# Reordering the last chunk's layer steps against the previous chunk's normalisation on the Scalar and Vector engines, with simpler group ranges

A Trainium2 kernel in raw Bass, reviewed for correctness before it was run.

## The reference

~~~python
import numpy as np
import jax
import jax.numpy as jnp
def _softmax(x, axis=-1):
    return jax.nn.softmax(x, axis=axis)
def _gelu(x):
    return jax.nn.gelu(x, approximate=True)
def _silu(x):
    return jax.nn.silu(x)
def _sigmoid(x):
    return jax.nn.sigmoid(x)
def _layernorm(x, axis=-1, eps=1e-05):
    m = jnp.mean(x, axis=axis, keepdims=True)
    v = jnp.var(x, axis=axis, keepdims=True)
    return (x - m) / jnp.sqrt(v + eps)
def _scatter_add(tgt, idx, src, axis=0):
    return tgt.at[idx].add(src)
def _segment_sum(src, seg, n):
    return jax.ops.segment_sum(src, seg, n)
kernel_name = 'mk_adj_resnorm_d1_adj_r2_ec4b5b'
def setup_inputs(seed: int=0):
    np.random.seed(seed)
    _w = jnp.asarray
    def _rec_inputs():
        import jax
        import jax.numpy as jnp
        _gk = jax.random.key(seed)
        x = -0.0005207 + 1.001 * jax.random.normal(jax.random.fold_in(_gk, 1), (4096, 128), jnp.float32)
        _a = jax.random.bernoulli(jax.random.fold_in(_gk, 2), 0.00195312, (4096, 4096))
        _a = jnp.logical_or(_a, jnp.swapaxes(_a, -1, -2))
        _a = jnp.logical_or(_a, jnp.eye(4096, dtype=bool))
        _af = _a.astype(jnp.float32)
        _af = _af * jax.random.uniform(jax.random.fold_in(_gk, 3), (4096, 4096), jnp.float32, 0.05, 1)
        adj = _af
        return (x, adj)
    x, adj = _rec_inputs()
    def _L0_gnn_setup():
        import jax, jax.numpy as jnp
        import numpy as np
        N = 4096
        D = 128
        L = 3
        def _cxin_conv(x, a, eps, W, b):
            ax = a @ x
            h = ax + (1.0 + eps[0]) * ax
            for i in range(L):
                h = jax.nn.relu(h @ W[i].T + b[i])
            return h
        key = jax.random.key(seed)
        ks = jax.random.split(key, 8)
        s = 1.0 / np.sqrt(D)
        return {'x1': jax.random.normal(ks[0], (N, D), jnp.float32), 'x2': jax.random.normal(ks[1], (N, D), jnp.float32), 'G1': jax.random.uniform(ks[2], (N, N), jnp.float32), 'G2': jax.random.uniform(ks[3], (N, N), jnp.float32), 'eps1': jnp.zeros((1,), jnp.float32), 'eps2': jnp.zeros((1,), jnp.float32), 'W1': jax.random.normal(ks[4], (L, D, D), jnp.float32) * s, 'b1': jnp.zeros((L, D), jnp.float32), 'W2': jax.random.normal(ks[5], (L, D, D), jnp.float32) * s, 'b2': jnp.zeros((L, D), jnp.float32), 'Wm': jax.random.normal(ks[6], (D, 2 * D), jnp.float32) * (1.0 / np.sqrt(2 * D)), 'bm': jnp.zeros((D,), jnp.float32)}
    _L0_gnn_all = _L0_gnn_setup()
    _L0_gnn_in = {k: v for k, v in _L0_gnn_all.items() if k in ('x2', 'eps1', 'eps2', 'W1', 'b1', 'W2', 'b2', 'Wm', 'bm')}
    del _L0_gnn_all
    return {'x': x, 'adj': adj, 'L0_gnn_x2': _L0_gnn_in['x2'], 'L0_gnn_eps1': _L0_gnn_in['eps1'], 'L0_gnn_eps2': _L0_gnn_in['eps2'], 'L0_gnn_W1': _L0_gnn_in['W1'], 'L0_gnn_b1': _L0_gnn_in['b1'], 'L0_gnn_W2': _L0_gnn_in['W2'], 'L0_gnn_b2': _L0_gnn_in['b2'], 'L0_gnn_Wm': _L0_gnn_in['Wm'], 'L0_gnn_bm': _L0_gnn_in['bm']}
def reference(x, adj, L0_gnn_x2, L0_gnn_eps1, L0_gnn_eps2, L0_gnn_W1, L0_gnn_b1, L0_gnn_W2, L0_gnn_b2, L0_gnn_Wm, L0_gnn_bm):
    import jax
    import jax.numpy as jnp
    def _L0_gnn_ref(x1, x2, G1, G2, eps1, eps2, W1, b1, W2, b2, Wm, bm):
        import jax, jax.numpy as jnp
        import numpy as np
        N = 4096
        D = 128
        L = 3
        def _cxin_conv(x, a, eps, W, b):
            ax = a @ x
            h = ax + (1.0 + eps[0]) * ax
            for i in range(L):
                h = jax.nn.relu(h @ W[i].T + b[i])
            return h
        out1 = _cxin_conv(x1, G1, eps1, W1, b1)
        out2 = _cxin_conv(x2, G2, eps2, W2, b2)
        merged = jnp.concatenate((out1, out2), axis=1)
        return merged @ Wm.T + bm
    x = _layernorm(x + _L0_gnn_ref(x, L0_gnn_x2, adj, adj, L0_gnn_eps1, L0_gnn_eps2, L0_gnn_W1, L0_gnn_b1, L0_gnn_W2, L0_gnn_b2, L0_gnn_Wm, L0_gnn_bm), axis=-1)
    return x
_drawn_inputs = setup_inputs
def setup_inputs(seed=0):
    import zlib
    import numpy as np
    out = dict(_drawn_inputs(seed))
    spreads = {'L0_gnn_b1': (0.0, 0.1), 'L0_gnn_b2': (0.0, 0.1), 'L0_gnn_bm': (0.0, 0.1)}
    factors = {}
    for name, (base, spread) in spreads.items():
        noise = np.random.default_rng([zlib.crc32(name.encode()), seed]).standard_normal(out[name].shape)
        drawn = base * np.exp(spread * noise) if base else spread * noise
        out[name] = jnp.asarray(drawn.astype(out[name].dtype))
    for name, factor in factors.items():
        out[name] = (out[name] * factor).astype(out[name].dtype)
    return out
~~~

## The kernel before

This version passed the check below.

~~~python
import concourse.bass as bass
from concourse import mybir
from contextlib import ExitStack
P = 128
def graph_layer_kernel(nc, xs, adj, eps, w1, b1, w2, b2, wm, bm, out):
    F32, F32R, BF16 = mybir.dt.float32, mybir.dt.float32r, mybir.dt.bfloat16
    ALU, ACT = mybir.AluOpType, mybir.ActivationFunctionType
    CHUNKS, GROUPS, _, _ = adj.shape
    _, N, D = xs.shape
    TILES = N // P
    GK = TILES // GROUPS
    CT = TILES // CHUNKS
    CW = CT * P
    HT = CT // 2
    HW = HT * P
    LAYERS = w1.shape[1]
    RAW, SPLIT = 4, 8
    LAST = CHUNKS - 1
    EPS = 1e-5
    WARM = 9
    out_tiles = out.rearrange("(p t) d -> p t d", p=P)
    out_chunks = out.rearrange("(p c t) d -> c p t d", p=P, t=CT)
    x_tiles = xs.rearrange("b (p t) d -> p b t d", p=P)
    ctx = ExitStack()
    with ctx:
        def sb(name, shape, dt=F32):
            return ctx.enter_context(nc.sbuf_tensor(name, shape, dt))
        def pb(name, shape):
            return ctx.enter_context(nc.psum_tensor(name, shape, F32))
        def sem(name):
            return ctx.enter_context(nc.semaphore(name))
        a_raw = sb("a_raw", [P, RAW, GK * CW])
        a_hi = sb("a_hi", [P, SPLIT, GK * CW], F32R)
        a_lo = sb("a_lo", [P, SPLIT, GK * CW], F32R)
        x_raw = sb("x_raw", [P, 2, TILES, D])
        x_hi = sb("x_hi", [P, 2, TILES, D], F32R)
        x_lo = sb("x_lo", [P, 2, TILES, D], F32R)
        w_raw = sb("w_raw", [P, 2 * LAYERS + 2, D])
        w_hi = sb("w_hi", [P, 2 * LAYERS, D], F32R)
        w_lo = sb("w_lo", [P, 2 * LAYERS, D], F32R)
        wm_parts = sb("wm_parts", [P, 2, 2, D], F32R)
        bias = sb("bias", [P, 2, LAYERS])
        eps_in = sb("eps_in", [P, 2])
        two_eps = sb("two_eps", [P, 2])
        bm_all = sb("bm_all", [P, D])
        var_eps = sb("var_eps", [P, 1])
        table_warm = sb("table_warm", [P, 1])
        pe_warm = sb("pe_warm", [P, CW], BF16)
        h = sb("h", [P, 2, CW])
        h_hi = sb("h_hi", [P, 2, CW], F32R)
        h_lo = sb("h_lo", [P, 2, CW], F32R)
        y = sb("y", [P, CT, D])
        y_out = sb("y_out", [P, CT, D])
        stats = sb("stats", [P, CT, 6])
        mean_var = sb("mean_var", [P, CT, 2])
        std = sb("std", [P, CT])
        rstd = sb("rstd", [P, CT])
        ps_ax = [pb(f"ps_ax{b}", [P, CW]) for b in range(2)]
        ps_z = [pb(f"ps_z{b}", [P, CW]) for b in range(2)]
        ps_m = pb("ps_m", [P, CT, 2, D])
        ps_ax_end = [pb(f"ps_ax_end{b}", [P, CW]) for b in range(2)]
        ps_m_end = ps_ax[0]
        x_landed = [sem(f"x_landed{g}") for g in range(GROUPS)]
        tile_landed = [sem(f"tile_landed{s}") for s in range(RAW * GK)]
        raw_landed = [sem(f"raw_landed{s}") for s in range(RAW)]
        w_landed = sem("w_landed")
        small_landed = sem("small_landed")
        bm_landed = sem("bm_landed")
        stored = sem("stored")
        last_stored = sem("last_stored")
        x_hi_ready = sem("x_hi_ready")
        x_lo_ready = sem("x_lo_ready")
        x_res_ready = sem("x_res_ready")
        w_hi_ready = sem("w_hi_ready")
        w_lo_ready = sem("w_lo_ready")
        const_ready = sem("const_ready")
        two_eps_ready = sem("two_eps_ready")
        pe_warm_ready = sem("pe_warm_ready")
        hi_ready = sem("hi_ready")
        lo_ready = sem("lo_ready")
        group_used = sem("group_used")
        ax_done = sem("ax_done")
        z_done = sem("z_done")
        h_ready = sem("h_ready")
        h_hi_ready = sem("h_hi_ready")
        h_lo_ready = sem("h_lo_ready")
        m_done = sem("m_done")
        y_hi_done = sem("y_hi_done")
        y_ready = sem("y_ready")
        stats_done = sem("stats_done")
        var_done = sem("var_done")
        std_done = sem("std_done")
        rstd_done = sem("rstd_done")
        y_out_ready = sem("y_out_ready")
        end_ax_ready = sem("end_ax_ready")
        end_h_ready = [sem(f"end_h_ready{u}") for u in range(HT)]
        end_z_done = [sem(f"end_z_done{u}") for u in range(HT)]
        def end_cols(u):
            return slice(HW + u * P, HW + (u + 1) * P)
        def split_count(c, g):
            return c * GROUPS + (TILES - GROUPS + g + 1)
        block = ctx.enter_context(nc.Block())
        @block.sync
        def _(sp):
            for g in range(GROUPS):
                tiles = slice(g * GK, (g + 1) * GK)
                sp.dma_start(x_raw[:, :, tiles, :], x_tiles[:, :, tiles, :]).then_inc(x_landed[g], 16)
                if g >= RAW:
                    sp.wait_ge(lo_ready, (g - RAW + 1) * GK)
                for k in range(GK):
                    sp.dma_start(a_raw[:, g % RAW, k * CW:(k + 1) * CW],
                                 adj[0, g, :, k * CW:(k + 1) * CW]).then_inc(tile_landed[g % RAW * GK + k], 16)
            with sp.Fori(1, LAST) as c:
                for g in range(GROUPS):
                    sp.wait_ge(lo_ready, split_count(c, g - RAW))
                    sp.dma_start(a_raw[:, g % RAW], adj[bass.ds(c, 1), g].rearrange("o p n -> p (o n)")).then_inc(raw_landed[g % RAW], 16)
            for g in range(GROUPS):
                sp.wait_ge(lo_ready, split_count(LAST, g - RAW))
                sp.dma_start(a_raw[:, g % RAW], adj[LAST, g]).then_inc(raw_landed[g % RAW], 16)
            for half in range(2):
                sp.wait_ge(y_out_ready, LAST + half + 1)
                tiles = slice(half * HT, (half + 1) * HT)
                sp.dma_start(out_chunks[LAST, :, tiles, :], y_out[:, tiles, :]).then_inc(last_stored, 16)
            sp.wait_ge(stored, 16 * LAST)
            sp.wait_ge(last_stored, 32)
        @block.gpsimd
        def _(pool):
            pool.wait_ge(x_hi_ready, 2)
            pool.dma_start(w_raw[:, 0:LAYERS], w1).then_inc(w_landed, 16)
            pool.dma_start(w_raw[:, LAYERS:2 * LAYERS], w2).then_inc(w_landed, 16)
            pool.dma_start(w_raw[:, 2 * LAYERS:], wm).then_inc(w_landed, 16)
            pool.dma_start(bias[:, 0], b1).then_inc(small_landed, 16)
            pool.dma_start(bias[:, 1], b2).then_inc(small_landed, 16)
            pool.dma_start(eps_in[:], eps[None, :].broadcast_to([P, 2])).then_inc(small_landed, 16)
            pool.dma_start(bm_all[:], bm[None, :].broadcast_to([P, D])).then_inc(bm_landed, 16)
            pool.wait_ge(bm_landed, 16)
            for c in range(CHUNKS):
                pool.wait_ge(x_lo_ready, (c + 1) * CT // GK)
                rows = x_raw[:, 0, c * CT:(c + 1) * CT, :]
                nc.gpsimd.tensor_tensor(rows, rows, bm_all[:, None, :].broadcast_to([P, CT, D]),
                                        ALU.add).then_inc(x_res_ready, 1)
            with pool.Fori(0, LAST) as c:
                pool.wait_ge(y_out_ready, c + 1)
                pool.dma_start(out_chunks[bass.ds(c, 1)].rearrange("o p t d -> p (o t d)"),
                               y_out[:].rearrange("p t d -> p (t d)")).then_inc(stored, 16)
        @block.scalar
        def _(act):
            def split_hi(c, g):
                act.wait_ge(raw_landed[g % RAW], (c * (GROUPS // RAW) + (g // RAW + 1 - GROUPS // RAW)) * 16)
                act.wait_ge(group_used, c * GROUPS + (g - SPLIT + 1))
                nc.scalar.activation(a_hi[:, g % SPLIT], a_raw[:, g % RAW], ACT.Copy).then_inc(hi_ready, 1)
            def ax_hi(s, last_group, w):
                for b in range(2):
                    if b == 0:
                        act.wait_ge(ax_done, s + 1)
                    else:
                        act.wait_ge(group_used, last_group)
                    nc.scalar.activation(h_hi[:, b, 0:w], ps_ax[b][:, 0:w], ACT.Copy,
                                         scale=two_eps[:, b:b + 1]).then_inc(h_hi_ready, 1)
            def relu(s, l, w):
                for b in range(2):
                    act.wait_ge(z_done, s * (2 * LAYERS) + (2 * l + b + 1))
                    nc.scalar.activation(h[:, b, 0:w], ps_z[b][:, 0:w], ACT.Relu,
                                         bias=bias[:, b, l:l + 1]).then_inc(h_ready, 1)
            def std_dev(s, tiles):
                act.wait_ge(var_done, s + 1)
                nc.scalar.activation(std[:, tiles], mean_var[:, tiles, 1], ACT.Sqrt,
                                     bias=var_eps[:]).then_inc(std_done, 1)
            act.wait_ge(const_ready, 1)
            nc.scalar.activation(table_warm[:], var_eps[:], ACT.Sqrt)
            for g in range(GROUPS):
                tiles = slice(g * GK, (g + 1) * GK)
                act.wait_ge(x_landed[g], 16)
                nc.scalar.activation(x_hi[:, :, tiles, :], x_raw[:, :, tiles, :], ACT.Copy).then_inc(x_hi_ready, 1)
                for k in range(GK):
                    act.wait_ge(tile_landed[g % RAW * GK + k], (g // RAW + 1) * 16)
                    if g >= SPLIT and k == 0:
                        act.wait_ge(group_used, g - SPLIT + 1)
                    cols = slice(k * CW, (k + 1) * CW)
                    nc.scalar.activation(a_hi[:, g % SPLIT, cols], a_raw[:, g % RAW, cols],
                                         ACT.Copy).then_inc(hi_ready, 1)
                if g == GROUPS - 2:
                    act.wait_ge(w_landed, 48)
                    nc.scalar.activation(w_hi[:], w_raw[:, 0:2 * LAYERS], ACT.Copy)
                    nc.scalar.activation(wm_parts[:, :, 0, :], w_raw[:, 2 * LAYERS:], ACT.Copy).then_inc(w_hi_ready, 1)
                    act.wait_ge(small_landed, 48)
                    act.wait_ge(two_eps_ready, 1)
            with act.Fori(1, LAST) as c:
                split_hi(c, 0)
                split_hi(c, 1)
                ax_hi(c - 1, c * GROUPS, CW)
                for l in range(LAYERS):
                    split_hi(c, 2 * l + 2)
                    split_hi(c, 2 * l + 3)
                    relu(c - 1, l, CW)
                for g in range(2 * LAYERS + 2, 2 * LAYERS + 7):
                    split_hi(c, g)
                std_dev(c - 1, slice(0, CT))
                for g in range(2 * LAYERS + 7, GROUPS):
                    split_hi(c, g)
            split_hi(LAST, 0)
            split_hi(LAST, 1)
            ax_hi(LAST - 1, LAST * GROUPS, CW)
            for l in range(LAYERS):
                for g in range(4 * l + 2, 4 * l + 6) if l else (2, 3):
                    split_hi(LAST, g - 2 * bool(l))
                relu(LAST - 1, l, CW)
            for g in range(4 * LAYERS, GROUPS - 2):
                split_hi(LAST, g)
            act.wait_ge(m_done, LAST)
            ax_hi(LAST, LAST * GROUPS + GROUPS // 2, HW)
            split_hi(LAST, GROUPS - 2)
            split_hi(LAST, GROUPS - 1)
            relu(LAST, 0, HW)
            std_dev(LAST - 1, slice(0, CT))
            for l in range(1, LAYERS):
                relu(LAST, l, HW)
            for b in range(2):
                if b == 0:
                    std_dev(LAST, slice(0, HT))
                for l in range(LAYERS):
                    act.wait_ge(end_z_done[0], b * LAYERS + l + 1)
                    nc.scalar.activation(h[:, b, end_cols(0)], ps_z[0][:, 0:P], ACT.Relu,
                                         bias=bias[:, b, l:l + 1]).then_inc(end_h_ready[0], 1)
            std_dev(LAST + 1, slice(HT, CT))
        @block.vector
        def _(dve):
            def split_lo(c, g):
                dve.wait_ge(hi_ready, split_count(c, g))
                nc.vector.tensor_tensor(a_lo[:, g % SPLIT], a_raw[:, g % RAW], a_hi[:, g % SPLIT].bitcast(F32),
                                        ALU.subtract).then_inc(lo_ready, 1)
            def ax_lo(s, w):
                for b in range(2):
                    dve.wait_ge(h_hi_ready, s * (2 * LAYERS + 2) + (b + 1))
                    nc.vector.scalar_tensor_tensor(out=h_lo[:, b, 0:w], in0=ps_ax[b][:, 0:w],
                                                   scalar=two_eps[:, b:b + 1], in1=h_hi[:, b, 0:w].bitcast(F32),
                                                   op0=ALU.mult, op1=ALU.subtract).then_inc(h_lo_ready, 1)
            def split_h(s, l, w):
                for b in range(2):
                    n = 2 * l + b + 1
                    dve.wait_ge(h_ready, s * (2 * LAYERS) + n)
                    nc.vector.tensor_copy(h_hi[:, b, 0:w], h[:, b, 0:w]).then_inc(h_hi_ready, 1)
                    dve.wait_ge(h_hi_ready, s * (2 * LAYERS + 2) + (2 + n))
                    nc.vector.tensor_tensor(h_lo[:, b, 0:w], h[:, b, 0:w], h_hi[:, b, 0:w].bitcast(F32),
                                            ALU.subtract).then_inc(h_lo_ready, 1)
            def norm_sum(s, rows, tiles):
                dve.wait_ge(m_done, s + 1)
                nc.vector.tensor_tensor(y[:, tiles, :], ps_m[:, tiles, 0, :], rows, ALU.add).then_inc(y_hi_done, 1)
                dve.wait_ge(y_hi_done, s + 1)
                nc.vector.tensor_tensor(y[:, tiles, :], ps_m[:, tiles, 1, :], y[:, tiles, :], ALU.add).then_inc(y_ready, 1)
            def norm_stats(s, tiles):
                dve.wait_ge(y_ready, s + 1)
                for t in range(tiles.start, tiles.stop):
                    last = nc.vector.bn_stats(stats[:, t, :], y[:, t, :])
                last.then_inc(stats_done, 1)
            def norm_var(tiles):
                for t in range(tiles.start, tiles.stop):
                    last = nc.vector.bn_aggr(mean_var[:, t, :], stats[:, t, :])
                last.then_inc(var_done, 1)
            def norm_apply(s, tiles):
                dve.wait_ge(std_done, s + 1)
                nc.vector.reciprocal(rstd[:, tiles], std[:, tiles]).then_inc(rstd_done, 1)
                dve.wait_ge(rstd_done, s + 1)
                for t in range(tiles.start, tiles.stop):
                    last = nc.vector.tensor_scalar(y_out[:, t, :], y[:, t, :], mean_var[:, t, 0:1], rstd[:, t:t + 1],
                                                   ALU.subtract, ALU.mult)
                last.then_inc(y_out_ready, 1)
            ALL, HALF, OTHER_HALF = slice(0, CT), slice(0, HT), slice(HT, CT)
            nc.vector.memset(pe_warm[:], 0.0).then_inc(pe_warm_ready, 1)
            nc.vector.memset(var_eps[:], EPS).then_inc(const_ready, 1)
            for g in range(GROUPS):
                tiles = slice(g * GK, (g + 1) * GK)
                dve.wait_ge(x_hi_ready, g + 1)
                nc.vector.tensor_tensor(x_lo[:, :, tiles, :], x_raw[:, :, tiles, :], x_hi[:, :, tiles, :].bitcast(F32),
                                        ALU.subtract).then_inc(x_lo_ready, 1)
                for k in range(GK):
                    dve.wait_ge(hi_ready, g * GK + k + 1)
                    cols = slice(k * CW, (k + 1) * CW)
                    nc.vector.tensor_tensor(a_lo[:, g % SPLIT, cols], a_raw[:, g % RAW, cols],
                                            a_hi[:, g % SPLIT, cols].bitcast(F32), ALU.subtract).then_inc(lo_ready, 1)
                if g == GROUPS - 2:
                    dve.wait_ge(w_hi_ready, 1)
                    nc.vector.tensor_tensor(w_lo[:], w_raw[:, 0:2 * LAYERS], w_hi[:].bitcast(F32), ALU.subtract)
                    nc.vector.tensor_tensor(wm_parts[:, :, 1, :], w_raw[:, 2 * LAYERS:],
                                            wm_parts[:, :, 0, :].bitcast(F32), ALU.subtract).then_inc(w_lo_ready, 1)
                if g == GROUPS - 3:
                    dve.wait_ge(small_landed, 48)
                    nc.vector.tensor_scalar(two_eps[:], eps_in[:], 1.0, 1.0, ALU.add, ALU.add).then_inc(two_eps_ready, 1)
            dve.wait_ge(two_eps_ready, 1)
            dve.wait_ge(x_res_ready, CHUNKS)
            with dve.Fori(1, LAST) as c:
                split_lo(c, 0)
                split_lo(c, 1)
                ax_lo(c - 1, CW)
                for l in range(LAYERS):
                    split_lo(c, 2 * l + 2)
                    split_lo(c, 2 * l + 3)
                    split_h(c - 1, l, CW)
                for g in range(2 * LAYERS + 2, 2 * LAYERS + 5):
                    split_lo(c, g)
                norm_sum(c - 1, x_raw[:, 0, bass.ds((c - 1) * CT, CT), :], ALL)
                norm_stats(c - 1, ALL)
                dve.wait_ge(stats_done, c)
                split_lo(c, 2 * LAYERS + 5)
                norm_var(ALL)
                split_lo(c, 2 * LAYERS + 6)
                norm_apply(c - 1, ALL)
                for g in range(2 * LAYERS + 7, GROUPS - 1):
                    split_lo(c, g)
                dve.wait_ge(stored, c * 16)
                split_lo(c, GROUPS - 1)
            split_lo(LAST, 0)
            split_lo(LAST, 1)
            ax_lo(LAST - 1, CW)
            for l in range(LAYERS):
                for g in range(4 * l + 2, 4 * l + 6) if l else (2, 3):
                    split_lo(LAST, g - 2 * bool(l))
                split_h(LAST - 1, l, CW)
            for g in range(4 * LAYERS, GROUPS - 2):
                split_lo(LAST, g)
            ax_lo(LAST, HW)
            split_lo(LAST, GROUPS - 2)
            split_lo(LAST, GROUPS - 1)
            split_h(LAST, 0, HW)
            norm_sum(LAST - 1, x_raw[:, 0, (LAST - 1) * CT:LAST * CT, :], ALL)
            norm_stats(LAST - 1, ALL)
            dve.wait_ge(stats_done, LAST)
            norm_var(ALL)
            split_h(LAST, 1, HW)
            norm_apply(LAST - 1, ALL)
            split_h(LAST, 2, HW)
            for b in range(2):
                dve.wait_ge(ax_done, LAST + 2 + b)
                nc.vector.tensor_scalar(h[:, b, HW:], ps_ax_end[b][:, 0:HW], two_eps[:, b:b + 1], None,
                                        ALU.mult).then_inc(end_ax_ready, 1)
                for l in range(LAYERS):
                    if b == 0 and l == 0:
                        norm_sum(LAST, x_raw[:, 0, LAST * CT:LAST * CT + HT, :], HALF)
                        norm_stats(LAST, HALF)
                        dve.wait_ge(stats_done, LAST + 1)
                        norm_var(HALF)
                    if b == 0 and l == 1:
                        dve.wait_ge(stored, LAST * 16)
                        norm_apply(LAST, HALF)
                    dve.wait_ge(end_z_done[1], b * LAYERS + l + 1)
                    nc.vector.tensor_scalar(h[:, b, end_cols(1)], ps_z[1][:, 0:P], bias[:, b, l:l + 1], 0.0,
                                            ALU.add, ALU.max).then_inc(end_h_ready[1], 1)
            dve.wait_ge(m_done, LAST + 2)
            nc.vector.tensor_tensor(y[:, OTHER_HALF, :], ps_m_end[:, 0:HW].rearrange("p (t d) -> p t d", d=D),
                                    x_raw[:, 0, LAST * CT + HT:, :], ALU.add).then_inc(y_ready, 1)
            norm_stats(LAST + 1, OTHER_HALF)
            dve.wait_ge(stats_done, LAST + 2)
            norm_var(OTHER_HALF)
            norm_apply(LAST + 1, OTHER_HALF)
        @block.tensor
        def _(pe):
            def matmul3(dst, w_parts, m_parts, start, stop):
                (wh, wl), (mh, ml) = w_parts, m_parts
                nc.tensor.matmul(dst, wh, mh, start=start, stop=False)
                nc.tensor.matmul(dst, wl, mh, start=False, stop=False)
                return nc.tensor.matmul(dst, wh, ml, start=False, stop=stop)
            def adj_branch(ps, b, g, t0, tiles, w):
                for k in range(tiles):
                    t = t0 + k
                    cols = slice(k * w, (k + 1) * w)
                    last = matmul3(ps[b][:, 0:w], (x_hi[:, b, t, :], x_lo[:, b, t, :]),
                                   (a_hi[:, g % SPLIT, cols], a_lo[:, g % SPLIT, cols]), t == 0, t == TILES - 1)
                return last
            def adj_pair(c, l):
                halves = isinstance(c, int) and c == LAST
                tiles, w = (2 * GK, HW) if halves else (GK, CW)
                groups = GROUPS // 2 if halves else GROUPS
                for b in range(2):
                    if l == 0:
                        pe.wait_ge(h_lo_ready, (c - 1) * (2 * LAYERS + 2) + (b + 1))
                    for g in (2 * l, 2 * l + 1):
                        if b == 0:
                            pe.wait_ge(lo_ready, split_count(c, g))
                        last = adj_branch(ps_ax, b, g, g * tiles, tiles, w)
                        if b == 1:
                            last.then_inc(group_used, 1)
                        elif g == groups - 1:
                            last.then_inc(ax_done, 1)
            def layer(s, l, w):
                for b in range(2):
                    pe.wait_ge(h_lo_ready, s * (2 * LAYERS + 2) + (2 * l + b + 1))
                    i = b * LAYERS + l
                    matmul3(ps_z[b][:, 0:w], (w_hi[:, i, :], w_lo[:, i, :]), (h_hi[:, b, 0:w], h_lo[:, b, 0:w]),
                            True, True).then_inc(z_done, 1)
            def merge(s, tiles):
                pe.wait_ge(h_lo_ready, s * (2 * LAYERS + 2) + (2 * LAYERS + 2))
                for t in range(tiles):
                    cols = slice(t * P, (t + 1) * P)
                    dst = ps_m[:, t].rearrange("p a d -> p (a d)")
                    for b in range(2):
                        wm_b = wm_parts[:, b].rearrange("p a d -> p (a d)")
                        nc.tensor.matmul(dst, h_hi[:, b, cols], wm_b, start=b == 0, stop=False)
                        last = nc.tensor.matmul(dst, h_lo[:, b, cols], wm_b, start=False, stop=b == 1)
                last.then_inc(m_done, 1)
            PAIRS = GROUPS // 2
            pe.wait_ge(pe_warm_ready, 1)
            for _ in range(WARM):
                nc.tensor.matmul(ps_z[0][:], pe_warm[:, 0:P], pe_warm[:], start=True, stop=True)
            for t in range(TILES - 2 * GK):
                g, k = divmod(t, GK)
                cols = slice(k * CW, (k + 1) * CW)
                hi, lo = a_hi[:, g % SPLIT, cols], a_lo[:, g % SPLIT, cols]
                if k == 0:
                    pe.wait_ge(x_lo_ready, g + 1)
                pe.wait_ge(hi_ready, t + 1)
                for b in range(2):
                    nc.tensor.matmul(ps_ax[b][:], x_hi[:, b, t, :], hi, start=t == 0, stop=False)
                    nc.tensor.matmul(ps_ax[b][:], x_lo[:, b, t, :], hi, start=False, stop=False)
                pe.wait_ge(lo_ready, t + 1)
                for b in range(2):
                    last = nc.tensor.matmul(ps_ax[b][:], x_hi[:, b, t, :], lo, start=False, stop=False)
                if k == GK - 1:
                    last.then_inc(group_used, 1)
            pe.wait_ge(x_lo_ready, GROUPS)
            pe.wait_ge(lo_ready, TILES)
            for b in range(2):
                for g in (GROUPS - 2, GROUPS - 1):
                    last = adj_branch(ps_ax, b, g, g * GK, GK, CW)
                    if b == 1:
                        last.then_inc(group_used, 1)
                if b == 0:
                    last.then_inc(ax_done, 1)
            pe.wait_ge(w_lo_ready, 1)
            with pe.Fori(1, LAST) as c:
                adj_pair(c, 0)
                for l in range(LAYERS):
                    layer(c - 1, l, CW)
                    adj_pair(c, l + 1)
                merge(c - 1, CT)
                for l in range(LAYERS + 1, PAIRS):
                    adj_pair(c, l)
            for l in range(LAYERS):
                adj_pair(LAST, l)
                layer(LAST - 1, l, CW)
            adj_pair(LAST, LAYERS)
            merge(LAST - 1, CT)
            def end_layer(b, l):
                for u in range(HT):
                    if l == 0:
                        pe.wait_ge(end_ax_ready, b + 1)
                    else:
                        pe.wait_ge(end_h_ready[u], b * LAYERS + l)
                    nc.tensor.matmul(ps_z[u][:, 0:P], w_raw[:, b * LAYERS + l, :], h[:, b, end_cols(u)],
                                     start=True, stop=True).then_inc(end_z_done[u], 1)
            def end_merge(b):
                for u in range(HT):
                    pe.wait_ge(end_h_ready[u], (b + 1) * LAYERS)
                    last = nc.tensor.matmul(ps_m_end[:, u * D:(u + 1) * D], h[:, b, end_cols(u)],
                                            w_raw[:, 2 * LAYERS + b, :], start=b == 0 and u == 0,
                                            stop=b == 1 and u == HT - 1)
                return last
            half_pairs = [(g, g + 1) for g in range(GROUPS // 2, GROUPS, 2)]
            for l, pair in enumerate(half_pairs):
                for g in pair:
                    pe.wait_ge(lo_ready, split_count(LAST, g))
                    last = adj_branch(ps_ax_end, 0, g, (g - GROUPS // 2) * 2 * GK, 2 * GK, HW)
                if l < LAYERS:
                    layer(LAST, l, HW)
                else:
                    last.then_inc(ax_done, 1)
                    merge(LAST, HT)
            for l, pair in enumerate(half_pairs):
                for g in pair:
                    last = adj_branch(ps_ax_end, 1, g, (g - GROUPS // 2) * 2 * GK, 2 * GK, HW)
                if l < LAYERS:
                    end_layer(0, l)
                else:
                    last.then_inc(ax_done, 1)
            end_merge(0)
            for l in range(LAYERS):
                end_layer(1, l)
            end_merge(1).then_inc(m_done, 1)
def kernel(x, adj, L0_gnn_x2, L0_gnn_eps1, L0_gnn_eps2, L0_gnn_W1, L0_gnn_b1, L0_gnn_W2, L0_gnn_b2, L0_gnn_Wm,
           L0_gnn_bm):
    import numpy as np
    import concourse.bacc as bacc
    from concourse.bass_utils import run_bass_kernel_spmd
    n, d = x.shape
    tiles, chunk_tiles, groups = n // P, 4, 16
    chunks, group_tiles, half_tiles = tiles // chunk_tiles, tiles // groups, chunk_tiles // 2
    by_tile = np.asarray(adj).reshape(P, chunks, chunk_tiles, P, tiles).transpose(1, 4, 3, 2, 0)
    blocks = np.empty((chunks, groups, P, group_tiles * chunk_tiles * P), adj.dtype)
    blocks[:-1] = (by_tile[:-1].reshape(chunks - 1, groups, group_tiles, P, chunk_tiles, P)
                   .transpose(0, 1, 3, 2, 4, 5).reshape(blocks[:-1].shape))
    blocks[-1] = (by_tile[-1].reshape(groups // 2, 2 * group_tiles, P, 2, half_tiles, P)
                  .transpose(3, 0, 2, 1, 4, 5).reshape(blocks[-1].shape))
    layers = lambda w: np.asarray(w).transpose(2, 0, 1)
    arrays = {
        "xs": np.stack([np.asarray(x), np.asarray(L0_gnn_x2)]),
        "adj": blocks,
        "eps": np.concatenate([np.asarray(L0_gnn_eps1), np.asarray(L0_gnn_eps2)]),
        "w1": layers(L0_gnn_W1),
        "b1": np.asarray(L0_gnn_b1).T,
        "w2": layers(L0_gnn_W2),
        "b2": np.asarray(L0_gnn_b2).T,
        "wm": np.asarray(L0_gnn_Wm).reshape(d, 2, d).transpose(2, 1, 0),
        "bm": np.asarray(L0_gnn_bm),
    }
    arrays = {f"in_{k}": np.ascontiguousarray(v) for k, v in arrays.items()}
    nc = bacc.Bacc("TRN2", target_bir_lowering=False, num_devices=1)
    args = [nc.dram_tensor(k, v.shape, mybir.dt.from_np(v.dtype), kind="ExternalInput").ap() for k, v in arrays.items()]
    out = nc.dram_tensor("out", (n, d), mybir.dt.float32, kind="ExternalOutput").ap()
    graph_layer_kernel(nc, *args, out)
    r = run_bass_kernel_spmd(nc, [arrays], core_ids=[0])
    return r.results[0]["out"]
~~~

## The change

The tail of the kernel interleaves the first half of the last chunk's three-layer MLP with the residual and layer norm of chunk LAST-1. The change brings layer 1's relu and its hi/lo split ahead of that normalisation, and layer 2's split ahead of the final scaling, so that TensorE gets its next operands sooner. The group ranges of the last chunk's adjacency splits are also rewritten in a more direct form.

~~~diff
--- before.py
+++ after.py
@@ -201,20 +201,21 @@
             split_hi(LAST, 0)
             split_hi(LAST, 1)
             ax_hi(LAST - 1, LAST * GROUPS, CW)
             for l in range(LAYERS):
-                for g in range(4 * l + 2, 4 * l + 6) if l else (2, 3):
-                    split_hi(LAST, g - 2 * bool(l))
+                for g in range(max(2, 4 * l), 4 * l + 4):
+                    split_hi(LAST, g)
                 relu(LAST - 1, l, CW)
             for g in range(4 * LAYERS, GROUPS - 2):
                 split_hi(LAST, g)
             act.wait_ge(m_done, LAST)
             ax_hi(LAST, LAST * GROUPS + GROUPS // 2, HW)
             split_hi(LAST, GROUPS - 2)
             split_hi(LAST, GROUPS - 1)
             relu(LAST, 0, HW)
+            relu(LAST, 1, HW)
             std_dev(LAST - 1, slice(0, CT))
-            for l in range(1, LAYERS):
+            for l in range(2, LAYERS):
                 relu(LAST, l, HW)
             for b in range(2):
                 if b == 0:
                     std_dev(LAST, slice(0, HT))
@@ -312,24 +313,25 @@
             split_lo(LAST, 0)
             split_lo(LAST, 1)
             ax_lo(LAST - 1, CW)
             for l in range(LAYERS):
-                for g in range(4 * l + 2, 4 * l + 6) if l else (2, 3):
-                    split_lo(LAST, g - 2 * bool(l))
+                for g in range(max(2, 4 * l), 4 * l + 4):
+                    split_lo(LAST, g)
                 split_h(LAST - 1, l, CW)
             for g in range(4 * LAYERS, GROUPS - 2):
                 split_lo(LAST, g)
             ax_lo(LAST, HW)
             split_lo(LAST, GROUPS - 2)
             split_lo(LAST, GROUPS - 1)
             split_h(LAST, 0, HW)
+            split_h(LAST, 1, HW)
             norm_sum(LAST - 1, x_raw[:, 0, (LAST - 1) * CT:LAST * CT, :], ALL)
             norm_stats(LAST - 1, ALL)
             dve.wait_ge(stats_done, LAST)
             norm_var(ALL)
-            split_h(LAST, 1, HW)
+            for l in range(2, LAYERS):
+                split_h(LAST, l, HW)
             norm_apply(LAST - 1, ALL)
-            split_h(LAST, 2, HW)
             for b in range(2):
                 dve.wait_ge(ax_done, LAST + 2 + b)
                 nc.vector.tensor_scalar(h[:, b, HW:], ps_ax_end[b][:, 0:HW], two_eps[:, b:b + 1], None,
                                         ALU.mult).then_inc(end_ax_ready, 1)
~~~

## The check

The check is the build for the chip, then a run in the instruction-level simulator with its race detector on. The run must end, and the outputs must be finite and agree with the reference within bounds. The ways it can end:

A. it passes
B. a data race: two accesses to the same memory (SBUF, PSUM or DRAM) that nothing orders, a PSUM bank conflict among them
C. a semaphore race: a wait that different increments can meet, or an increment or clear that is not ordered with a wait and can change what the wait sees
D. deadlock or hang: instructions wait on each other for ever, whether the build finds the cycle, the simulator stops, or the run times out
E. NaN or inf turns up in an output or on the way
F. wrong values: finite, but they differ from the reference by more than the check allows
G. a read of memory that was never written or still holds another tile's data, or an access out of bounds
H. the build refuses the kernel: no space, an operand or instruction that the hardware rules do not allow, or a check of the builder such as low-precision accumulation
I. the chip stops the program with an error

## The review, before the run

The shapes give CHUNKS=8, GROUPS=16, GK=2, CT=4, HW=256, LAYERS=3, LAST=7.

**Group ranges.** The old expression gave (2,3), (4..7), (8..11). `range(max(2, 4 * l), 4 * l + 4)` gives the same three lists. Both engines then run 12, 13 and later 14, 15. The order and counts of `hi_ready`, `lo_ready` and `group_used` are unchanged.

**Deadlock.** This is the first risk, because two in-order streams moved.
- ACT now runs relu(7,0), relu(7,1), std_dev(6), relu(7,2).
- DVE runs split_h(7,0), split_h(7,1), norm_sum/stats/var(6), split_h(7,2), norm_apply(6).
- relu(7,1) needs `z_done` 45 and 46. Those come from layer(7,1), which needs `h_lo_ready` 59 and 60 from split_h(7,0), so normalisation is not involved.
- split_h(7,1) raises `h_lo_ready` to 61 and 62, which frees layer(7,2) and brings `z_done` to 47 and 48.
- std_dev(6) needs `var_done` 7, and DVE posts it before it waits in split_h(7,2) for `h_ready` 47 and 48.
- norm_apply(6) needs `std_done` 7, which ACT posts before relu(7,2).
- merge(7) needs `h_lo_ready` 64, which split_h(7,2) supplies.
- DVE then waits for `ax_done` 9 and `m_done` 8, and PE supplies both without needing norm_apply.

No cycle exists.

**ps_m.** merge(7) overwrites tiles that norm_sum(6) reads. It waits for `h_lo_ready` 64, and split_h(7,2) still follows norm_stats. norm_stats itself waits for `y_ready` 7, so both PSUM reads are complete. Had split_h(7,2) moved above norm_sum, this would race; it did not.

**h, h_hi, h_lo, ps_z.** Each layer step passes through `z_done`, `h_ready`, `h_hi_ready`, `h_lo_ready` and back to PE. relu(7,1) overwrites `h` only after layer(7,1) has seen split_h(7,0) finish. layer(7,2) overwrites `ps_z[b]` only after relu(7,1,b). The moves leave these chains alone, and the first and second column halves of `h` remain disjoint.

**h_hi_ready has two producers.** ACT's ax_hi(7) is still behind `act.wait_ge(m_done, LAST)`, so all of chunk 6's DVE increments come first. Chunk 7's DVE increments follow ACT's two.

**mean_var, std, rstd, stats.** norm_apply(6) waits for `std_done` 7, so ACT has finished with `mean_var`. The next write of `mean_var` follows DVE's own `y_hi_done`, `y_ready` and `stats_done` waits.

**y_out.** The last loop trip waits for `stored` 96 before norm_apply(6). norm_apply(7) still waits for `stored` 112.

**Least trusted: y between norm_apply(6) and norm_sum(7).** Formerly split_h(7,2) stood between them, and its self-wait on `h_hi_ready` closed off norm_apply's reads of `y`. Now DVE goes from norm_apply(6) through the `ax_done` wait and the `h[:, b, HW:]` scaling to `nc.vector.tensor_tensor(y[:, tiles, :], ps_m[:, tiles, 0, :], rows, ALU.add)`.
- The waits on `ax_done` 9 and `m_done` 8 depend only on DVE work before norm_apply, so no semaphore covers this pair.
- It is a write after a read on one in-order engine. The reads of tiles 0 and 1 are followed by the tile 2 and 3 operations and the `h` scaling before the write.
- The Trainium skill's VectorE page measures the missing-semaphore hazard for read-after-write, and says the next operation waits for the pipe to empty. A later write cannot overtake these reads.
- The remaining risk is a detector that demands a semaphore even here. The code's explicit self-waits all guard read-after-write, so it does not settle the question.

**Numerics, shapes, build.** No arithmetic, access pattern, dtype or allocation changes. `range(2, LAYERS)` runs once. PSUM still uses eight banks. Every read still follows its write.

Chances: A 73%, B 18%, C 2%, D 3%, E 0.5%, F 1.5%, G 1%, H 0.7%, I 0.3%.

Forecast: A.

## The result

The version failed with a data race.

~~~text
RaceCondition: Single-core race (core 0)
WRITE(y) without proper synchronization with prior op READ(y) which is DVE instruction #379, but this WRITE is only synchronized with DVE instructions through #378.
Prior Instruction I-1055 : DVE TensorScalarPtr wait:S[rstd_done]>=7 out=[dt.float32@y_out_set:[[512, 128], [1, 128]]] in=[dt.float32@y_set:[[512, 128], [1, 128]], dt.float32@mean_var_set:[[8, 128], [1, 1]], dt.float32@rstd_set:[[4, 128], [1, 1]]] op0=AluOpType.subtract reverse0=False op1=AluOpType.mult reverse1=False apply_transpose=False is_tensor_scalar_addr=False is_scalar_tensor_tensor=False is_tensor_tensor_scan=False negate_second_output=False 
Current Instruction I-1062 : DVE TensorTensor wait:S[m_done]>=8 out=[dt.float32@y_set:[[512, 128], [1, 256]]] in=[dt.float32@ps_m_set:[[1024, 128], [256, 2], [1, 128]], dt.float32@x_raw_set+3584:[[8192, 128], [1, 256]]] op=AluOpType.add  update:S[y_hi_done]++1
~~~

## The repair

A later version passed the same check. Against the failing version:

~~~diff
--- before.py
+++ after.py
@@ -337,6 +337,7 @@
                                         ALU.mult).then_inc(end_ax_ready, 1)
                 for l in range(LAYERS):
                     if b == 0 and l == 0:
+                        dve.wait_ge(y_out_ready, LAST)
                         norm_sum(LAST, x_raw[:, 0, LAST * CT:LAST * CT + HT, :], HALF)
                         norm_stats(LAST, HALF)
                         dve.wait_ge(stats_done, LAST + 1)
~~~

## Why

**The fault.** In the failing version the Vector stream runs `split_h(LAST, l, HW)` for l = 2, then `norm_apply(LAST - 1, ALL)`, then the final `for b in range(2)` loop. `norm_apply` for s = 6 ends with four `tensor_scalar` operations that read `y` tiles 0 to 3. The next write of `y` is the first addition of `norm_sum(LAST, ...)` with HALF. It writes tiles 0 and 1, the 256 columns in the tool's output pattern.

The message names exactly this pair. The prior instruction reads the first 128 columns of `y` and carries `wait:S[rstd_done]>=7`, so it is tile 0 of `norm_apply` for s = 6. The current one writes `y` from `ps_m` and `x_raw` at offset 3584 = 28 × 128, which is LAST*CT rows of D, with `wait:S[m_done]>=8`.

**What the waits cover.** Between the read and the write the Vector engine waits twice.
- `dve.wait_ge(ax_done, LAST + 2 + b)` asks for 9 at b = 0. PE posts it after `layer(LAST, 2, HW)`, which needs `h_lo_ready` up to 62. `split_h` of layer 1 posts that.
- `dve.wait_ge(m_done, s + 1)` asks for 8. PE posts it in `merge(LAST, HT)`, which needs `h_lo_ready` 64. `split_h` of layer 2 posts that.

Both increments depend on Vector work that now stands before `norm_apply`. The `h` scaling between them posts `end_ax_ready`, but PE waits for that only after this merge, so it adds nothing.

The newest Vector completion that the engine has awaited is therefore the reciprocal, through `rstd_done` 7. It is the instruction just ahead of the tile 0 read in code order. That matches "only synchronized with DVE instructions through #378" with the read at #379. That #378 is the reciprocal is inferred; the tool does not print it.

**Why the version before passed.** There `split_h(LAST, 2, HW)` followed `norm_apply`. Its waits on its own `h_hi_ready` increments, 56 + 2 + 5 = 63 and then 64, are met by Vector copies issued after the reads, so they ordered the reads as a side effect. Inside the loop, `dve.wait_ge(stored, c * 16)` does the same job, since that store waits for `y_out_ready`. In the tail, layer 2's split also posted `h_lo_ready` 64 after the reads, so the `m_done` 8 wait covered them too. Moving that split ahead of `norm_apply` took away both covers.

**The repair.** It adds one line, `dve.wait_ge(y_out_ready, LAST)`, before `norm_sum(LAST, ...)`. `y_out_ready` stands at 6 after the six loop trips, and the last operation of `norm_apply` for s = 6 raises it to 7 = LAST. Only the Vector engine increments it, so the value cannot come from elsewhere. Its holder precedes the waiter in the same stream, so no cycle can form. The wait orders the completion of the reads before the write of `y`. That is a real ordering of the reported pair, not a way round the check.

**What is not involved.** The repair leaves in place the rewritten group ranges, the move of `relu(LAST, 1, HW)`, the move of `split_h(LAST, 1, HW)` and the new loop over layer 2, and that version passes. Only the new position of layer 2's split relative to `norm_apply` matters.

**Not settled.** The message prints tile 0 only. By the same count tile 1's read was uncovered too. Restoring the old place of `split_h(LAST, 2, HW)` should also work (not run).

## On a chip

Harm on a chip is doubtful and nothing shown settles it: this is a write after a read in one in-order Vector queue, with later tile operations and the `h` scaling issued in between. The VectorE page of the Trainium skill reports stale data only for a same-engine read after write, but it also says that the gap between operations is no data-visibility fence.

## The review in hindsight

The review found the right pair and the right reason: split_h(7,2) no longer stands between norm_apply(6) and norm_sum(7), and "no semaphore covers this pair". It then chose A, giving B 18%.

The step that went wrong is the one from "A later write cannot overtake these reads." to a forecast of A. The sentence argues about the engine, while the check includes a race detector that goes by awaited completions. The review named a stricter detector as the remaining risk, but its forecast rested on engine order standing in for a semaphore in a write after read. It leaned on the pipe emptying, although the same page adds that an operation which is not held starts earlier.

It also wrote that the code's self-waits "all guard read-after-write, so it does not settle the question". Checking how the passing version orders `y` would have shown more. In the tail, the `h_hi_ready` self-waits of layer 2's split cover the reads, and in the loop `dve.wait_ge(stored, c * 16)` covers them. In that version no reuse of `y` stood without a covering wait, so its pass gave no support for an exemption, and the change took the tail's cover away.

## What to carry to other kernels

When instructions move within one engine's stream, list the waits they carried and ask which other pairs those waits ordered by accident. This detector does not take program order on the Vector engine as ordering for a write after a read: the engine must have awaited, directly or through other engines, the completion of the read or of a later compute instruction in its stream, or have executed an explicit drain between the two. For each buffer reused in a tail, find that wait by name. If there is none, a self-wait on the last reader's semaphore orders that engine's own reads; readers on other engines need their own check.
